# A change to a kernel

A Trainium2 kernel in raw Bass for eight cores. Each change is traced through the code before it is run; then its result is given, and at the end why.

## The inputs

From the reference program:

~~~python
kernel_name = 'mk_prb_d1_jaxref_4096_d99dc6'
def setup_inputs(seed: int = 0):
    np.random.seed(seed)
    _w = jnp.asarray
    def _L0_attn_setup():
        import jax, jax.numpy as jnp
        import numpy as np
        import math
        NUM_HEADS = 32
        HEAD_DIM = 128
        HIDDEN = NUM_HEADS * HEAD_DIM
        BATCH = 2
        SEQ = 2048
        def _alibi_slopes(n_heads):
            closest_pow2 = 2 ** math.floor(math.log2(n_heads))
            base = 2.0 ** (-2.0 ** (-(math.log2(closest_pow2) - 3)))
            slopes = [base ** i for i in range(1, closest_pow2 + 1)]
            if closest_pow2 != n_heads:
                extra_base = 2.0 ** (-2.0 ** (-(math.log2(2 * closest_pow2) - 3)))
                n_extra = min(closest_pow2, n_heads - closest_pow2)
                slopes += [extra_base ** i for i in range(1, 2 * n_extra + 1, 2)]
            return jnp.asarray(slopes, dtype=jnp.float32)
        key = jax.random.key(seed)
        k1, k2, k3, k4 = jax.random.split(key, 4)
        hidden_states = jax.random.normal(k1, (BATCH, SEQ, HIDDEN), dtype=jnp.float32)
        Wq = jax.random.normal(k2, (HIDDEN, HIDDEN), dtype=jnp.float32) * 0.02
        Wkv = jax.random.normal(k3, (HIDDEN, 2 * HEAD_DIM), dtype=jnp.float32) * 0.02
        Wo = jax.random.normal(k4, (HIDDEN, HIDDEN), dtype=jnp.float32) * 0.02
        return {'hidden_states': hidden_states, 'Wq': Wq, 'Wkv': Wkv, 'Wo': Wo}
    _L0_attn_in = _L0_attn_setup()
    def _L0_ffn_setup():
        import jax, jax.numpy as jnp
        import numpy as np
        BLOCK = 32
        key = jax.random.key(seed)
        k1, k2, k3 = jax.random.split(key, 3)
        B, S, I, O = (2, 2048, 4096, 4096)
        A = jax.random.normal(k1, (B, S, I), dtype=jnp.float32)
        w_q = jax.random.randint(k2, (O, I), 0, 255, dtype=jnp.int32)
        scales = jax.random.uniform(k3, (O, I // BLOCK), dtype=jnp.float32) * 0.05
        return {'A': A, 'w_q': w_q, 'scales': scales}
    _L0_ffn_in = _L0_ffn_setup()
    _d = {
        "L0_attn_hidden_states": _L0_attn_in["hidden_states"],
        "L0_attn_Wq": _L0_attn_in["Wq"],
        "L0_attn_Wkv": _L0_attn_in["Wkv"],
        "L0_attn_Wo": _L0_attn_in["Wo"],
        "L0_ffn_w_q": _L0_ffn_in["w_q"],
        "L0_ffn_scales": _L0_ffn_in["scales"],
    }
    _x0 = _d["L0_attn_hidden_states"]
    _d["L0_attn_hidden_states"] = jax.random.normal(jax.random.fold_in(jax.random.key(seed), 1), (4, 2048, 4096), dtype=_x0.dtype)
    del _x0
    return _d
~~~

## The kernel

This version passes the check below. Parts that the changes do not touch are left out, as marked.

~~~python
import math
from contextlib import ExitStack
import numpy as np
import concourse.bass as bass
import concourse.mybir as mybir
from concourse.bass_utils import run_bass_kernel_spmd
F32 = mybir.dt.float32
BF16 = mybir.dt.bfloat16
I32 = mybir.dt.int32
AF = mybir.ActivationFunctionType
ALU = mybir.AluOpType
B, S, D = 4, 2048, 4096
NH, HD = 32, 128
NT = 16
ATT_SCALE = 1.0 / math.sqrt(HD)
RING = 5
UPFRONT = 4
ESLOTS = 8
LAG = 2
SPAN_MAX = 54.0
UNDERFLOW = 104.0
def _alibi_slopes(n_heads):
    cp2 = 2 ** math.floor(math.log2(n_heads))
    base = 2.0 ** (-2.0 ** (-(math.log2(cp2) - 3)))
    slopes = [base ** i for i in range(1, cp2 + 1)]
    if cp2 != n_heads:
        eb = 2.0 ** (-2.0 ** (-(math.log2(2 * cp2) - 3)))
        ne = min(cp2, n_heads - cp2)
        slopes += [eb ** i for i in range(1, 2 * ne + 1, 2)]
    return np.asarray(slopes, dtype=np.float64)
SLOPES = _alibi_slopes(NH)
def chrono_q(half, j):
    return 2 * j + half
def chrono_k(half, kb):
    return 2 * kb + half if kb < 8 else (2 * (kb - 8) - 1 + half) % NT
def perm_chrono_blocks(half):
# ... lines 37 to 49 left out
    units, tiles, segs = [], [], []
    n_mask = 0
# ... lines 52 to 92 left out
UNITS, TILES, SEGS = attention_plan()
NTILES = len(TILES)
NSEG = len(SEGS)
def build_bias(half):
    out = np.zeros((128, NSEG), dtype=np.float64)
    p = np.arange(128, dtype=np.float64)
    for n, (h, r, kb, a, b) in enumerate(SEGS):
        w = q_tile_blocks(h)
        j0 = 4 * r + a // w * w
        shift = chrono_q(half, j0) * 128 + (2 * (w - 1) + 1) * 64 - 0.5
        ck = chrono_k(half, kb)
        if ck > chrono_q(half, 4 * r + b - 1):
            out[:, n] = -30000.0
        else:
            out[:, n] = SLOPES[h] * (ck * 128 + p - shift)
    return out.astype(np.float32)
def build_masks():
    return np.triu(np.ones((128, 128), dtype=np.float32))
SEMS = ("xld00", "xld01", "xld10", "xld11", "xld20", "xld21", "bias", "masks", "ident", "wkv", "panel2", "ring0", "ring1", "ring2", "ring3", "ring4",
        "xt0", "xt1", "sc0", "sc1", "sc2", "out0", "out1",
        "ones", "eps", "bn", "std", "rcp", "xn", "xtr", "xev", "kvmm", "kvev", "vtr", "vtev",
        "q0mm", "q0ev", "qmm", "qev", "smm", "exp", "mask", "av", "rec", "norm", "deq", "fmm", "omm", "oev")
def build_nc():
    nc = bass.Bass("TRN2", target_bir_lowering=False)
    x_d = nc.dram_tensor("x", [S, D], F32, kind="ExternalInput").ap()
    xt_d = nc.dram_tensor("xt", [D, 1024], F32, kind="ExternalInput").ap()
    wq_d = nc.dram_tensor("wq", [NH, 128, D], F32, kind="ExternalInput").ap()
    wkv_d = nc.dram_tensor("wkv", [128, 2 * D], F32, kind="ExternalInput").ap()
    wo_d = nc.dram_tensor("wo", [32, 128, D], F32, kind="ExternalInput").ap()
    wqi_d = nc.dram_tensor("wqi", [32, 128, D], I32, kind="ExternalInput").ap()
    scales_d = nc.dram_tensor("scales", [32, 128, 128], F32, kind="ExternalInput").ap()
    ident_d = nc.dram_tensor("ident", [128, 128], F32, kind="ExternalInput").ap()
    masks_d = nc.dram_tensor("masks", [128, 128], F32, kind="ExternalInput").ap()
    bias_d = nc.dram_tensor("bias", [128, NSEG], F32, kind="ExternalInput").ap()
    out_d = nc.dram_tensor("out", [D, 1024], F32, kind="ExternalOutput").ap()
    with ExitStack() as stk:
        en = stk.enter_context
        sem = {k: en(nc.semaphore(k)) for k in SEMS}
        xnt = en(nc.sbuf_tensor("xnt", [128, 32 * 1024], BF16))
        kt = en(nc.sbuf_tensor("kt", [128, NT * 128], BF16))
        vt = en(nc.sbuf_tensor("vt", [128, NT * 128], BF16))
        ident = en(nc.sbuf_tensor("ident_s", [128, 128], BF16))
        ones = en(nc.sbuf_tensor("ones_s", [128, 128], BF16))
        masks = en(nc.sbuf_tensor("masks_s", [128, 128], BF16))
        bias = en(nc.sbuf_tensor("bias_s", [128, NSEG], F32))
        scl = en(nc.sbuf_tensor("scl", [128, 3 * 128], F32))
        ring = [en(nc.sbuf_tensor(f"ring{i}_s", [128, D], BF16)) for i in range(2)]
        st1 = ExitStack()
        en1 = st1.enter_context
        en1(nc.sbuf_tensor("qat_first", [128, UPFRONT * 1024], BF16))
        xn_tm = en1(nc.sbuf_tensor("xn_tm", [128, 2 * 2048], BF16))
        xnt_o = en1(nc.sbuf_tensor("xnt_o", [128, 2 * 32 * 256], BF16))
        wkv = en1(nc.sbuf_tensor("wkv_s", [128, 2 * D], BF16))
        xblk = en1(nc.sbuf_tensor("xblk", [128, 3 * D], F32))
        vtmp = en1(nc.sbuf_tensor("vtmp", [128, 256], BF16))
        lnst = en1(nc.sbuf_tensor("lnst", [128, 2 * 48], F32))
        lnag = en1(nc.sbuf_tensor("lnag", [128, 4], F32))
        lnsd = en1(nc.sbuf_tensor("lnsd", [128, 4], F32))
        eps = en1(nc.sbuf_tensor("eps_s", [128, 1], F32))
        psA_tr = en1(nc.psum_tensor("psA_tr", [128, 2048], BF16))
        psA_k = en1(nc.psum_tensor("psA_k", [128, 512], F32))
        psA_v = en1(nc.psum_tensor("psA_v", [128, 512], F32))
        psA_vt = en1(nc.psum_tensor("psA_vt", [128, 1024], BF16))
        st1.close()
        qat = en(nc.sbuf_tensor("qat", [128, NH * 1024], BF16))
        ring += [en(nc.sbuf_tensor(f"ring{i}_s", [128, D], BF16)) for i in range(2, RING)]
        st2 = ExitStack()
        en2 = st2.enter_context
        expb = en2(nc.sbuf_tensor("expb", [128, ESLOTS * 512], BF16))
        recb = en2(nc.sbuf_tensor("recb", [128, 512], F32))
        ps_sc = en2(nc.psum_tensor("ps_sc", [128, 1024], F32))
        ps_av = en2(nc.psum_tensor("ps_av", [128, 1024], F32))
        ps_sum = en2(nc.psum_tensor("ps_sum", [128, 1024], F32))
        ps_q = en2(nc.psum_tensor("ps_q", [128, 1024], F32))
        st2.close()
        xt = en(nc.sbuf_tensor("xt_s", [128, 2 * 1024], F32))
        outst = en(nc.sbuf_tensor("outst", [128, 2 * 1024], F32))
        ps_o = en(nc.psum_tensor("ps_o", [128, 4 * 1024], F32))
        def panel_source(n):
            if n < 32:
                return wq_d[n]
            return (wqi_d if n % 2 == 0 else wo_d)[(n - 32) // 2]
        def ring_slot(n):
            return n if n < 2 else (n - 3) % RING
        def ring_landed(n):
            if n == 2:
                return sem["panel2"], 16
            k = ring_slot(n)
            return sem[f"ring{k}"], 16 if n < 2 else ((n - 3) // RING + 1 + (k < 2)) * 16
        def panel(n):
            return xnt_o[:, 8192:8192 + D] if n == 2 else ring[ring_slot(n)][:]
        stage_jobs = {
# ... lines 185 to 217 left out
        q0_jobs = [j for j in all_jobs if j[0] == "q"]
        kv_order = [j[1] for j in all_jobs if j[0] == "kv"]
        assert kv_order == [j[1] for j in all_jobs if j[0] == "vt"]
        def q0_count(h):
            return max(n for n, j in enumerate(q0_jobs) if j[1] == h) + 1
        def sync_program(e):
            for t in range(NT):
                for f in range(2):
                    if t >= 3:
                        e.wait_ge(sem["xn"], 2 * (t - 3) + f + 1)
                    e.dma_start(out=xblk[:, t % 3 * D + f * 2048:t % 3 * D + (f + 1) * 2048],
                                in_=x_d[t * 128:(t + 1) * 128, f * 2048:(f + 1) * 2048]).then_inc(
                                    sem[f"xld{t % 3}{f}"], 16)
            e.dma_start(out=bias[:], in_=bias_d).then_inc(sem["bias"], 16)
            for ob in range(3):
                e.dma_start(out=scl[:, ob * 128:(ob + 1) * 128], in_=scales_d[ob]).then_inc(sem[f"sc{ob}"], 16)
            e.wait_ge(sem["norm"], 64)
            e.wait_ge(sem["av"], NTILES)
            for ob in range(2):
                e.dma_start(out=xt[:, ob * 1024:(ob + 1) * 1024],
                            in_=xt_d[ob * 128:(ob + 1) * 128, :]).then_inc(sem[f"xt{ob}"], 16)
            for ob in range(32):
                e.wait_ge(sem["oev"], 2 * ob + 2)
                b = ob % 2
                e.dma_start(out=out_d[ob * 128:(ob + 1) * 128, :],
                            in_=outst[:, b * 1024:(b + 1) * 1024]).then_inc(sem[f"out{b}"], 16)
                if ob + 3 < 32:
                    e.wait_ge(sem["deq"], ob + 1)
                    e.dma_start(out=scl[:, ob % 3 * 128:(ob % 3 + 1) * 128],
                                in_=scales_d[ob + 3]).then_inc(sem[f"sc{ob % 3}"], 16)
                if ob + 2 < 32:
                    e.dma_start(out=xt[:, b * 1024:(b + 1) * 1024],
                                in_=xt_d[(ob + 2) * 128:(ob + 3) * 128, :]).then_inc(sem[f"xt{b}"], 16)
            for b in range(2):
                e.wait_ge(sem[f"out{b}"], 16 * 16)
        def gpsimd_program(e):
            e.memset(eps[:], 1e-5).then_inc(sem["eps"], 1)
            e.memset(ones[:], 1.0).then_inc(sem["ones"], 1)
            e.dma_start(out=ident[:], in_=ident_d).then_inc(sem["ident"], 16)
            e.wait_ge(sem["xld11"], 16)
            e.dma_start(out=panel(0), in_=panel_source(0)).then_inc(sem["ring0"], 16)
            e.wait_ge(sem["xld01"], 2 * 16)
            e.dma_start(out=panel(1), in_=panel_source(1)).then_inc(sem["ring1"], 16)
            e.wait_ge(sem["xld21"], 2 * 16)
            e.dma_start(out=panel(2), in_=panel_source(2)).then_inc(sem["panel2"], 16)
            e.wait_ge(sem["q0mm"], q0_count(0))
            e.dma_start(out=panel(3), in_=panel_source(3)).then_inc(ring_landed(3)[0], 16)
            e.wait_ge(sem["xld21"], 3 * 16)
            e.dma_start(out=wkv[:], in_=wkv_d).then_inc(sem["wkv"], 16)
            e.dma_start(out=masks[:], in_=masks_d).then_inc(sem["masks"], 16)
            e.wait_ge(sem["xld01"], 5 * 16)
            for n in range(4, 96):
                if n == 4:
                    e.wait_ge(sem["q0mm"], q0_count(1))
                elif n == 5:
                    e.wait_ge(sem["xn"], 32)
                elif n >= 8:
                    m = n - RING
                    if m < UPFRONT:
                        e.wait_ge(sem["q0mm"], q0_count(m))
                    elif m < 32:
                        e.wait_ge(sem["qmm"], 2 * (m - UPFRONT + 1))
                    elif m % 2 == 0:
                        e.wait_ge(sem["fmm"], (m - 32) // 2 + 1)
                    else:
                        e.wait_ge(sem["omm"], 2 * ((m - 32) // 2 + 1))
                e.dma_start(out=panel(n), in_=panel_source(n)).then_inc(ring_landed(n)[0], 16)
        def vector_program(e):
            def statistics(t, c0, c1):
                b3, b2 = t % 3, t % 2
                if c0 == 0:
                    if t >= 2:
                        e.wait_ge(sem["rcp"], t - 1)
                for c in range(c0, c1):
                    if c % 4 == 0:
                        e.wait_ge(sem[f"xld{b3}{c // 4}"], (t // 3 + 1) * 16)
                    ins = e.bn_stats(lnst[:, b2 * 48 + c * 6:b2 * 48 + (c + 1) * 6],
                                     xblk[:, b3 * D + c * 512:b3 * D + (c + 1) * 512])
                if c1 == 8:
                    ins.then_inc(sem["bn"], 1)
                    e.wait_ge(sem["bn"], 2 * t + 1)
                    if t >= 2:
                        e.wait_ge(sem["xn"], 2 * (t - 1))
                    e.bn_aggr(lnag[:, 2 * b2:2 * b2 + 2], lnst[:, b2 * 48:(b2 + 1) * 48]).then_inc(sem["bn"], 1)
# ... lines 302 to 304 left out
            def apply(t):
                e.wait_ge(sem["rcp"], t + 1)
                for f in range(2):
                    hb = 2 * t + f
                    if hb >= 2:
                        e.wait_ge(sem["xtr"], 2 * (hb - 1))
                    e.tensor_scalar(xn_tm[:, f * 2048:(f + 1) * 2048],
                                    xblk[:, t % 3 * D + f * 2048:t % 3 * D + (f + 1) * 2048],
                                    lnag[:, t % 2 * 2:t % 2 * 2 + 1], lnsd[:, 2 + t % 2:3 + t % 2],
                                    ALU.subtract, ALU.mult).then_inc(sem["xn"], 1)
# ... lines 315 to 326 left out
            def reciprocal_part(u, k):
                b = u % 2
                if k == 0:
                    e.wait_ge(sem["av"], UNITS[u]["last"] + 1)
                    if u >= 1:
                        e.wait_ge(sem["norm"], u)
                e.reciprocal(recb[:, k * 128:(k + 1) * 128],
                             ps_sum[:, b * 512 + k * 128:b * 512 + (k + 1) * 128]).then_inc(sem["rec"], 1)
            def normalize(u):
                b, c0 = u % 2, UNITS[u]["h"] * 1024 + UNITS[u]["r"] * 512
                e.wait_ge(sem["rec"], 4 * (u + 1))
                e.tensor_tensor(qat[:, c0:c0 + 512], ps_av[:, b * 512:(b + 1) * 512], recb[:],
                                ALU.mult).then_inc(sem["norm"], 1)
            def mask_tile(t):
                e.wait_ge(sem["exp"], t["T"] + 1)
                c0 = t["T"] % ESLOTS * 512 + t["diag"] * 128
                e.tensor_tensor(expb[:, c0:c0 + 128], expb[:, c0:c0 + 128], masks[:],
                                ALU.mult).then_inc(sem["mask"], 1)
            def dequant(ob):
                n = 32 + 2 * ob
                e.wait_ge(*ring_landed(n))
                e.wait_ge(sem[f"sc{ob % 3}"], (ob // 3 + 1) * 16)
                w = panel(n).rearrange("p (t c) -> p t c", c=128)
                s = bass.AP(scl, ob % 3 * 128, [[3 * 128, 128], [0, 32], [1, 128]])
                e.scalar_tensor_tensor(w, w, 128.0, s, ALU.subtract, ALU.mult).then_inc(sem["deq"], 1)
            e.wait_ge(sem["masks"], 16)
            for unit in UNITS:
                u = unit["u"]
                masked = [t for t in TILES[unit["first"]:unit["last"] + 1] if t["diag"] is not None]
                done = 0 if u >= 1 else 5
                for t in masked:
                    while done < min(t["T"] - unit["first"] - LAG, 5):
                        if done < 4:
                            reciprocal_part(u - 1, done)
                        else:
                            normalize(u - 1)
                        done += 1
                    mask_tile(t)
                while done < 5:
                    if done < 4:
                        reciprocal_part(u - 1, done)
                    else:
                        normalize(u - 1)
                    done += 1
                if u in (61, 63):
                    dequant((u - 61) // 2)
            for k in range(4):
                reciprocal_part(63, k)
            normalize(63)
            for ob in range(32):
                b = ob % 2
                e.wait_ge(sem[f"xt{b}"], (ob // 2 + 1) * 16)
                if ob >= 2:
                    e.wait_ge(sem[f"out{b}"], (ob // 2) * 16)
                for c in range(2):
                    e.wait_ge(sem["omm"], 2 * ob + c + 1)
                    p0 = (ob % 4) * 1024 + c * 512
                    e.tensor_tensor(outst[:, b * 1024 + c * 512:b * 1024 + (c + 1) * 512], ps_o[:, p0:p0 + 512],
                                    xt[:, b * 1024 + c * 512:b * 1024 + (c + 1) * 512],
                                    ALU.add).then_inc(sem["oev"], 1)
                if ob + 2 < 32:
                    dequant(ob + 2)
        def scalar_program(e):
            def kv_evac(pair):
                i = kv_order.index(pair)
                e.wait_ge(sem["kvmm"], i + 1)
                e.copy(kt[:, pair * 256:(pair + 1) * 256], psA_k[:, 0:256])
                if i >= 1:
                    e.wait_ge(sem["vtr"], i)
                e.copy(vtmp[:], psA_v[:, 0:256]).then_inc(sem["kvev"], 1)
            def v_evac(pair):
                e.wait_ge(sem["vtr"], kv_order.index(pair) + 1)
                e.copy(vt[:, pair * 256:(pair + 1) * 256], psA_vt[:, 0:256]).then_inc(sem["vtev"], 1)
            def root(t):
                e.wait_ge(sem["bn"], 2 * t + 2)
# ... lines 402 to 407 left out
                e.wait_ge(sem["q0mm"], n + 1)
                e.mul(qat[:, h * 1024 + pair * 256:h * 1024 + (pair + pairs) * 256],
                      ps_q[:, n % 2 * 512:n % 2 * 512 + pairs * 256], ATT_SCALE).then_inc(sem["q0ev"], 1)
            def stage_evacs(t, g):
                for job, _, after in stage_share(t, g):
                    if after == job_matmuls(job):
                        if job[0] == "kv":
                            kv_evac(job[1])
                        elif job[0] == "vt":
                            v_evac(job[1])
                        else:
                            q0_evac(job)
# ... lines 420 to 424 left out
                    e.wait_ge(sem["q0mm"], q0_count(2))
# ... lines 426 to 441 left out
            def q_evac(n):
                e.wait_ge(sem["qmm"], n + 1)
                h, c = UPFRONT + n // 2, n % 2
                e.mul(qat[:, h * 1024 + c * 512:h * 1024 + (c + 1) * 512], ps_q[:, c * 512:(c + 1) * 512],
                      ATT_SCALE).then_inc(sem["qev"], 1)
            e.wait_ge(sem["bias"], 16)
            for t in TILES:
                T = t["T"]
                e.wait_ge(sem["smm"], T + 1)
                if T >= ESLOTS:
                    e.wait_ge(sem["av"], T + 1 - ESLOTS)
                for a, b, col in t["segs"]:
                    ins = e.activation(expb[:, T % ESLOTS * 512 + a * 128:T % ESLOTS * 512 + b * 128],
                                       ps_sc[:, T % 2 * 512 + a * 128:T % 2 * 512 + b * 128], AF.Exp,
                                       bias=bias[:, col:col + 1])
                ins.then_inc(sem["exp"], 1)
                for n in q_done_after(T):
                    q_evac(n)
        first_tile = [min(t["T"] for t in TILES if t["h"] == h) for h in range(NH)]
        spare = [sum(0.259 + 0.107 * (b - a) for a, b, _ in t["segs"]) * 1.8 - 0.162 * (t["hi"] - t["lo"])
                 for t in TILES]
        q_done = [0]
        for t in TILES:
            T, h = t["T"], t["h"]
            even = 64 * (NH - UPFRONT) * sum(max(v, 0) for v in spare[:T + 1]) / sum(max(v, 0) for v in spare)
            due = 64 * (NH - UPFRONT)
            if h + 1 < NH:
                part = (T + 1 - first_tile[h]) / (first_tile[h + 1] - first_tile[h])
                due = 64 * max(h + 1 - UPFRONT + part, 0)
            q_done.append(int(min(max(even, due), 64 * (NH - UPFRONT))))
        def q_share(T):
            return range(q_done[T], q_done[T + 1])
        def q_done_after(T):
            return [m // 32 for m in q_share(T) if m % 32 == 31]
        def tensor_program(e):
            def x_transpose(t, g):
                gid = t * 4 + g
                e.wait_ge(sem["xn"], 2 * t + g // 2 + 1)
                if gid >= 2:
                    e.wait_ge(sem["xev"], gid - 1)
                for i in range(8):
                    c0 = (g * 8 + i) * 128
                    ins = e.transpose(psA_tr[:, g % 2 * 1024 + i * 128:g % 2 * 1024 + (i + 1) * 128],
                                      xn_tm[:, c0:c0 + 128], ident[:])
                ins.then_inc(sem["xtr"], 1)
            def kv_project(pair, a, b):
                if a == 0:
# ... lines 489 to 510 left out
                        e.wait_ge(sem["q0ev"], n - 1)
# ... lines 512 to 516 left out
                    ins.then_inc(sem["q0mm"], 1)
            def stage_matmuls(t, g):
                for job, a, b in stage_share(t, g):
                    if job[0] == "kv":
                        kv_project(job[1], a, b)
                    elif job[0] == "vt":
                        v_transpose(job[1])
                    else:
                        q0_project(job, a, b)
            def v_transpose(pair):
# ... lines 527 to 530 left out
                for i in range(2):
                    ins = e.transpose(psA_vt[:, i * 128:(i + 1) * 128], vtmp[:, i * 128:(i + 1) * 128], ident[:])
                ins.then_inc(sem["vtr"], 1)
            e.wait_ge(sem["ident"], 16)
            for t in range(NT):
# ... lines 536 to 540 left out
            def q_matmuls(share):
                for m in share:
                    n, dt = m // 32, m % 32
                    h, c = UPFRONT + n // 2, n % 2
                    if dt == 0:
                        if c == 0:
                            e.wait_ge(*ring_landed(h))
                        if n >= 2:
                            e.wait_ge(sem["qev"], n - 1)
                        else:
                            e.wait_ge(sem["q0ev"], len(q0_jobs))
                    ins = e.matmul(ps_q[:, c * 512:(c + 1) * 512], panel(h)[:, dt * 128:(dt + 1) * 128],
                                   xnt[:, dt * 1024 + c * 512:dt * 1024 + (c + 1) * 512],
                                   start=(dt == 0), stop=(dt == 31))
                    if dt == 31:
                        ins.then_inc(sem["qmm"], 1)
            def scores(t):
                T, h, r = t["T"], t["h"], t["r"]
                if T == UNITS[t["u"]]["first"]:
                    if h < UPFRONT:
                        e.wait_ge(sem["q0ev"], len(q0_jobs))
                    else:
                        e.wait_ge(sem["qev"], 2 * (h - UPFRONT) + r + 1)
                if T >= 2:
                    e.wait_ge(sem["exp"], T - 1)
                q0 = h * 1024 + r * 512
                e.matmul(ps_sc[:, T % 2 * 512 + t["lo"] * 128:T % 2 * 512 + t["hi"] * 128],
                         kt[:, t["kb"] * 128:(t["kb"] + 1) * 128],
                         qat[:, q0 + t["lo"] * 128:q0 + t["hi"] * 128],
                         start=True, stop=True).then_inc(sem["smm"], 1)
            def weighted_sum(t):
                T, u = t["T"], t["u"]
                b = u % 2
                first, last = T == UNITS[u]["first"], T == UNITS[u]["last"]
                e.wait_ge(sem["exp"], T + 1)
                if t["diag"] is not None:
                    e.wait_ge(sem["mask"], t["n_mask"])
                if first and u >= 2:
                    e.wait_ge(sem["norm"], u - 1)
                for ps, lhsT in ((ps_av, vt[:, t["kb"] * 128:(t["kb"] + 1) * 128]), (ps_sum, ones[:])):
                    for i, (lo, hi) in enumerate(t["runs"]):
                        ins = e.matmul(ps[:, b * 512 + lo * 128:b * 512 + hi * 128], lhsT,
                                       expb[:, T % ESLOTS * 512 + lo * 128:T % ESLOTS * 512 + hi * 128],
                                       start=(first and i == 0), stop=(last and i == len(t["runs"]) - 1))
                ins.then_inc(sem["av"], 1)
            e.wait_ge(sem["vtev"], 8)
            e.wait_ge(sem["ones"], 1)
            for T in range(NTILES + LAG):
                if T < NTILES:
                    scores(TILES[T])
                    q_matmuls(q_share(T))
                if T >= LAG:
                    weighted_sum(TILES[T - LAG])
            for ob in range(32):
                nf, no = 32 + 2 * ob, 33 + 2 * ob
                p0 = (ob % 4) * 1024
                e.wait_ge(sem["deq"], ob + 1)
                if ob == 0:
                    e.wait_ge(sem["exp"], NTILES)
                elif ob < 4:
                    e.wait_ge(sem["qev"], 2 * (NH - UPFRONT))
                    e.wait_ge(sem["norm"], 64)
                else:
                    e.wait_ge(sem["oev"], 2 * (ob - 3))
                for dt in range(32):
                    for c in range(2):
                        ins = e.matmul(ps_o[:, p0 + c * 512:p0 + (c + 1) * 512],
                                       panel(nf)[:, dt * 128:(dt + 1) * 128],
                                       xnt[:, dt * 1024 + c * 512:dt * 1024 + (c + 1) * 512],
                                       start=(dt == 0), stop=False)
                ins.then_inc(sem["fmm"], 1)
                e.wait_ge(*ring_landed(no))
                e.wait_ge(sem["norm"], 64)
                for h in range(NH):
                    for c in range(2):
                        ins = e.matmul(ps_o[:, p0 + c * 512:p0 + (c + 1) * 512],
                                       panel(no)[:, h * 128:(h + 1) * 128],
                                       qat[:, h * 1024 + c * 512:h * 1024 + (c + 1) * 512],
                                       start=False, stop=(h == NH - 1))
                        if h == NH - 1:
                            ins.then_inc(sem["omm"], 1)
        with nc.Block() as block:
            block.sync(sync_program)
# ... lines 624 to 672 left out
~~~

## The check

Each version is built for the chip and then run in the instruction-level simulator with its race detector on. The run must end, and the outputs must be finite and agree with the reference within bounds. A version can fail by a data race, a semaphore race, a deadlock, NaN or inf, wrong values, a read of memory that it has not written, or a refusal by the build. The simulator fills memory that was never written with NaN and refuses most reads of bytes that still belong to an earlier tile.

## Change 1, to the kernel above

~~~diff
--- before.py
+++ after.py
@@ -16,9 +16,10 @@
 RING = 5
 UPFRONT = 4
 ESLOTS = 8
-LAG = 2
+LAG = 3
 SPAN_MAX = 54.0
 UNDERFLOW = 104.0
+VECTOR_SUMS = (32, 63)
 def _alibi_slopes(n_heads):
     cp2 = 2 ** math.floor(math.log2(n_heads))
     base = 2.0 ** (-2.0 ** (-(math.log2(cp2) - 3)))
@@ -93,6 +94,55 @@
 UNITS, TILES, SEGS = attention_plan()
 NTILES = len(TILES)
 NSEG = len(SEGS)
+def summed_by_vector(u):
+    return VECTOR_SUMS[0] <= u < VECTOR_SUMS[1]
+def fill_plan():
+    n_panels = NH - UPFRONT + 32
+    need, own = [], []
+    for t in TILES:
+        unit = UNITS[t["u"]]
+        blocks, length = t["hi"] - t["lo"], unit["last"] + 1 - unit["first"]
+        scalar = sum(0.26 + 0.107 * (b - a) for a, b, _ in t["segs"])
+        vector = (0.22 if t["diag"] is not None else 0.0) + 4.4 / length
+        if summed_by_vector(t["u"]):
+            vector += 0.06 + 0.135 * blocks + 1.8 / length
+        need.append(max(scalar, vector))
+        own.append((2 if summed_by_vector(t["u"]) else 3) * 0.054 * blocks)
+    lo, hi = 0.0, 10.0
+    for _ in range(60):
+        k = (lo + hi) / 2
+        if sum(max(k * n - o, 0.0) for n, o in zip(need, own)) < n_panels * 64 * 0.218:
+            lo = k
+        else:
+            hi = k
+    even = [0.0]
+    for n, o in zip(need, own):
+        even.append(even[-1] + max(hi * n - o, 0.0))
+    even = [v * n_panels * 64 / even[-1] for v in even]
+    first_tile = [min(t["T"] for t in TILES if t["h"] == h) for h in range(NH)]
+    def end(i):
+        return next(T for T in range(NTILES) if even[T + 1] >= min(64 * (i + 1), n_panels * 64) - 0.5)
+    order, n_q, n_f = [], 0, 0
+    for i in range(n_panels):
+        q_left = NH - UPFRONT - n_q
+        due = any(end(min(i + 1 + k, n_panels - 1)) > first_tile[UPFRONT + n_q + k] - 3 for k in range(q_left))
+        if n_f == 32 or (q_left and due):
+            order.append(("q", UPFRONT + n_q))
+            n_q += 1
+        else:
+            order.append(("f", n_f))
+            n_f += 1
+    bounds = [(0, 0)] + [(first_tile[h] - 2, 64 * (order.index(("q", h)) + 1)) for h in range(UPFRONT, NH)]
+    done = []
+    for T in range(NTILES + 1):
+        v = even[T]
+        for (t0, v0), (t1, v1) in zip(bounds, bounds[1:]):
+            if t0 <= T and v0 <= v1:
+                v = max(v, min(v0 + (v1 - v0) * (T - t0) / (t1 - t0), v1))
+        done.append(max(int(v), done[-1] if done else 0))
+    done[-1] = n_panels * 64
+    return order, done
+FILL, FILL_DONE = fill_plan()
 def build_bias(half):
     out = np.zeros((128, NSEG), dtype=np.float64)
     p = np.arange(128, dtype=np.float64)
@@ -109,9 +159,10 @@
 def build_masks():
     return np.triu(np.ones((128, 128), dtype=np.float32))
 SEMS = ("xld00", "xld01", "xld10", "xld11", "xld20", "xld21", "bias", "masks", "ident", "wkv", "panel2", "ring0", "ring1", "ring2", "ring3", "ring4",
-        "xt0", "xt1", "sc0", "sc1", "sc2", "out0", "out1",
+        "xt0", "xt1", "xr0", "xr1", "fst0", "fst1", "sc0", "sc1", "sc2", "out0", "out1",
         "ones", "eps", "bn", "std", "rcp", "xn", "xtr", "xev", "kvmm", "kvev", "vtr", "vtev",
-        "q0mm", "q0ev", "qmm", "qev", "smm", "exp", "mask", "av", "rec", "norm", "deq", "fmm", "omm", "oev")
+        "q0mm", "q0ev", "fill", "qev", "fev", "smm", "exp", "mask", "acc", "merge", "high", "low", "usum", "av", "rec", "norm", "deq", "omm",
+        "oev")
 def build_nc():
     nc = bass.Bass("TRN2", target_bir_lowering=False)
     x_d = nc.dram_tensor("x", [S, D], F32, kind="ExternalInput").ap()
@@ -124,6 +175,7 @@
     ident_d = nc.dram_tensor("ident", [128, 128], F32, kind="ExternalInput").ap()
     masks_d = nc.dram_tensor("masks", [128, 128], F32, kind="ExternalInput").ap()
     bias_d = nc.dram_tensor("bias", [128, NSEG], F32, kind="ExternalInput").ap()
+    part_d = nc.dram_tensor("part", [D, 1024], F32, kind="Internal").ap()
     out_d = nc.dram_tensor("out", [D, 1024], F32, kind="ExternalOutput").ap()
     with ExitStack() as stk:
         en = stk.enter_context
@@ -160,6 +212,10 @@
         en2 = st2.enter_context
         expb = en2(nc.sbuf_tensor("expb", [128, ESLOTS * 512], BF16))
         recb = en2(nc.sbuf_tensor("recb", [128, 512], F32))
+        acc = en2(nc.sbuf_tensor("acc", [128, 2 * 512], F32))
+        acc_hl = en2(nc.sbuf_tensor("acc_hl", [128, 2 * 512], BF16))
+        xtf = en2(nc.sbuf_tensor("xtf", [128, 2 * 512], F32))
+        fst = en2(nc.sbuf_tensor("fst", [128, 2 * 512], F32))
         ps_sc = en2(nc.psum_tensor("ps_sc", [128, 1024], F32))
         ps_av = en2(nc.psum_tensor("ps_av", [128, 1024], F32))
         ps_sum = en2(nc.psum_tensor("ps_sum", [128, 1024], F32))
@@ -168,10 +224,10 @@
         xt = en(nc.sbuf_tensor("xt_s", [128, 2 * 1024], F32))
         outst = en(nc.sbuf_tensor("outst", [128, 2 * 1024], F32))
         ps_o = en(nc.psum_tensor("ps_o", [128, 4 * 1024], F32))
+        PANELS = [("q", h) for h in range(UPFRONT)] + FILL + [("o", ob) for ob in range(32)]
         def panel_source(n):
-            if n < 32:
-                return wq_d[n]
-            return (wqi_d if n % 2 == 0 else wo_d)[(n - 32) // 2]
+            kind, i = PANELS[n]
+            return {"q": wq_d, "f": wqi_d, "o": wo_d}[kind][i]
         def ring_slot(n):
             return n if n < 2 else (n - 3) % RING
         def ring_landed(n):
@@ -220,6 +276,20 @@
         assert kv_order == [j[1] for j in all_jobs if j[0] == "vt"]
         def q0_count(h):
             return max(n for n, j in enumerate(q0_jobs) if j[1] == h) + 1
+        def fill_share(T):
+            return range(FILL_DONE[T], FILL_DONE[T + 1]) if T < NTILES else range(0)
+        def chunks_done(T):
+            return [m // 32 for m in fill_share(T) if m % 32 == 31]
+        def chunks_before(kind, n):
+            return sum(FILL[k // 2][0] == kind for k in range(n))
+        def chunk_tile(n):
+            return next(T for T in range(NTILES) if FILL_DONE[T + 1] > 32 * n)
+        quarter_tile = {(ob, part): chunk_tile(2 * FILL.index(("f", ob))) - 8 + part
+                        for ob in range(32) for part in range(4)}
+        def dequant_parts(T):
+            return [k for k in sorted(quarter_tile) if quarter_tile[k] == T]
+        n_added = {t["T"]: k for k, t in enumerate(t for t in TILES if summed_by_vector(t["u"]))}
+        n_summed = {u: u - VECTOR_SUMS[0] for u in range(*VECTOR_SUMS)}
         def sync_program(e):
             for t in range(NT):
                 for f in range(2):
@@ -231,23 +301,38 @@
             e.dma_start(out=bias[:], in_=bias_d).then_inc(sem["bias"], 16)
             for ob in range(3):
                 e.dma_start(out=scl[:, ob * 128:(ob + 1) * 128], in_=scales_d[ob]).then_inc(sem[f"sc{ob}"], 16)
+            e.wait_ge(sem["xn"], 32)
+            for n in range(2):
+                e.dma_start(out=xtf[:, n * 512:(n + 1) * 512],
+                            in_=xt_d[0:128, n * 512:(n + 1) * 512]).then_inc(sem[f"xt{n}"], 16)
+            for n in range(64):
+                ob, c = n // 2, n % 2
+                e.wait_ge(sem["fev"], n + 1)
+                e.dma_start(out=part_d[ob * 128:(ob + 1) * 128, c * 512:(c + 1) * 512],
+                            in_=fst[:, c * 512:(c + 1) * 512]).then_inc(sem[f"fst{c}"], 16)
+                if ob + 1 < 32:
+                    e.dma_start(out=xtf[:, c * 512:(c + 1) * 512],
+                                in_=xt_d[(ob + 1) * 128:(ob + 2) * 128, c * 512:(c + 1) * 512]).then_inc(
+                                    sem[f"xt{c}"], 16)
+                if c == 1 and ob + 3 < 32:
+                    e.wait_ge(sem["deq"], 4 * (ob + 1))
+                    e.dma_start(out=scl[:, ob % 3 * 128:(ob % 3 + 1) * 128],
+                                in_=scales_d[ob + 3]).then_inc(sem[f"sc{ob % 3}"], 16)
+            for c in range(2):
+                e.wait_ge(sem[f"fst{c}"], 32 * 16)
             e.wait_ge(sem["norm"], 64)
             e.wait_ge(sem["av"], NTILES)
             for ob in range(2):
                 e.dma_start(out=xt[:, ob * 1024:(ob + 1) * 1024],
-                            in_=xt_d[ob * 128:(ob + 1) * 128, :]).then_inc(sem[f"xt{ob}"], 16)
+                            in_=part_d[ob * 128:(ob + 1) * 128, :]).then_inc(sem[f"xr{ob}"], 16)
             for ob in range(32):
                 e.wait_ge(sem["oev"], 2 * ob + 2)
                 b = ob % 2
                 e.dma_start(out=out_d[ob * 128:(ob + 1) * 128, :],
                             in_=outst[:, b * 1024:(b + 1) * 1024]).then_inc(sem[f"out{b}"], 16)
-                if ob + 3 < 32:
-                    e.wait_ge(sem["deq"], ob + 1)
-                    e.dma_start(out=scl[:, ob % 3 * 128:(ob % 3 + 1) * 128],
-                                in_=scales_d[ob + 3]).then_inc(sem[f"sc{ob % 3}"], 16)
                 if ob + 2 < 32:
                     e.dma_start(out=xt[:, b * 1024:(b + 1) * 1024],
-                                in_=xt_d[(ob + 2) * 128:(ob + 3) * 128, :]).then_inc(sem[f"xt{b}"], 16)
+                                in_=part_d[(ob + 2) * 128:(ob + 3) * 128, :]).then_inc(sem[f"xr{b}"], 16)
             for b in range(2):
                 e.wait_ge(sem[f"out{b}"], 16 * 16)
         def gpsimd_program(e):
@@ -275,12 +360,10 @@
                     m = n - RING
                     if m < UPFRONT:
                         e.wait_ge(sem["q0mm"], q0_count(m))
-                    elif m < 32:
-                        e.wait_ge(sem["qmm"], 2 * (m - UPFRONT + 1))
-                    elif m % 2 == 0:
-                        e.wait_ge(sem["fmm"], (m - 32) // 2 + 1)
+                    elif m < UPFRONT + len(FILL):
+                        e.wait_ge(sem["fill"], 2 * (m - UPFRONT + 1))
                     else:
-                        e.wait_ge(sem["omm"], 2 * ((m - 32) // 2 + 1))
+                        e.wait_ge(sem["omm"], 2 * (m - UPFRONT - len(FILL) + 1))
                 e.dma_start(out=panel(n), in_=panel_source(n)).then_inc(ring_landed(n)[0], 16)
         def vector_program(e):
             def statistics(t, c0, c1):
@@ -324,10 +407,38 @@
                 apply(t)
                 if t + 1 < NT:
                     statistics(t + 1, 4, 8)
+            def accumulate(t):
+                k, i = n_added[t["T"]], t["T"] - UNITS[t["u"]]["first"]
+                a0, s0, lo, hi = i % 2 * 512, t["T"] % ESLOTS * 512, t["lo"] * 128, t["hi"] * 128
+                e.wait_ge(sem["exp"], t["T"] + 1)
+                if t["diag"] is not None:
+                    e.wait_ge(sem["mask"], t["n_mask"])
+                if i < 2:
+                    if k >= 2:
+                        e.wait_ge(sem["merge"], n_summed[t["u"]])
+                        e.wait_ge(sem["low"], n_summed[t["u"]])
+                    e.tensor_copy(acc[:, a0:a0 + 512], expb[:, s0:s0 + 512]).then_inc(sem["acc"], 1)
+                else:
+                    e.wait_ge(sem["acc"], k - 1)
+                    e.tensor_tensor(acc[:, a0 + lo:a0 + hi], acc[:, a0 + lo:a0 + hi], expb[:, s0 + lo:s0 + hi],
+                                    ALU.add).then_inc(sem["acc"], 1)
+            def merge(u):
+                e.wait_ge(sem["acc"], n_added[UNITS[u]["last"]] + 1)
+                e.tensor_tensor(acc[:, 0:512], acc[:, 0:512], acc[:, 512:1024], ALU.add).then_inc(sem["merge"], 1)
+            def split(u):
+                e.wait_ge(sem["merge"], n_summed[u] + 1)
+                if n_summed[u] >= 1:
+                    e.wait_ge(sem["usum"], n_summed[u])
+                e.tensor_copy(acc_hl[:, 0:512], acc[:, 0:512]).then_inc(sem["high"], 1)
+                e.wait_ge(sem["high"], n_summed[u] + 1)
+                e.tensor_tensor(acc_hl[:, 512:1024], acc[:, 0:512], acc_hl[:, 0:512],
+                                ALU.subtract).then_inc(sem["low"], 1)
             def reciprocal_part(u, k):
                 b = u % 2
                 if k == 0:
                     e.wait_ge(sem["av"], UNITS[u]["last"] + 1)
+                    if summed_by_vector(u):
+                        e.wait_ge(sem["usum"], n_summed[u] + 1)
                     if u >= 1:
                         e.wait_ge(sem["norm"], u)
                 e.reciprocal(recb[:, k * 128:(k + 1) * 128],
@@ -342,40 +453,58 @@
                 c0 = t["T"] % ESLOTS * 512 + t["diag"] * 128
                 e.tensor_tensor(expb[:, c0:c0 + 128], expb[:, c0:c0 + 128], masks[:],
                                 ALU.mult).then_inc(sem["mask"], 1)
-            def dequant(ob):
-                n = 32 + 2 * ob
-                e.wait_ge(*ring_landed(n))
-                e.wait_ge(sem[f"sc{ob % 3}"], (ob // 3 + 1) * 16)
-                w = panel(n).rearrange("p (t c) -> p t c", c=128)
-                s = bass.AP(scl, ob % 3 * 128, [[3 * 128, 128], [0, 32], [1, 128]])
+            def dequant(ob, part):
+                n = PANELS.index(("f", ob))
+                if part == 0:
+                    e.wait_ge(*ring_landed(n))
+                    e.wait_ge(sem[f"sc{ob % 3}"], (ob // 3 + 1) * 16)
+                w = panel(n).rearrange("p (t c) -> p t c", c=128)[:, part * 8:(part + 1) * 8, :]
+                s = bass.AP(scl, ob % 3 * 128, [[3 * 128, 128], [0, 8], [1, 128]])
                 e.scalar_tensor_tensor(w, w, 128.0, s, ALU.subtract, ALU.mult).then_inc(sem["deq"], 1)
+            def fill_evac(n):
+                k, b = chunks_before("f", n), n % 2
+                e.wait_ge(sem["fill"], n + 1)
+                e.wait_ge(sem[f"xt{b}"], (k // 2 + 1) * 16)
+                if k >= 2:
+                    e.wait_ge(sem[f"fst{b}"], (k // 2) * 16)
+                e.tensor_tensor(fst[:, b * 512:(b + 1) * 512], ps_q[:, b * 512:(b + 1) * 512],
+                                xtf[:, b * 512:(b + 1) * 512], ALU.add).then_inc(sem["fev"], 1)
+            def finish_units(T):
+                for u in range(64):
+                    after = T - UNITS[u]["last"]
+                    if summed_by_vector(u):
+                        if after == 1:
+                            merge(u)
+                        elif after == 2:
+                            split(u)
+                        elif after in (6, 7):
+                            reciprocal_part(u, 2 * (after - 6))
+                            reciprocal_part(u, 2 * (after - 6) + 1)
+                        elif after == 8:
+                            normalize(u)
+                    elif LAG < after <= LAG + 4:
+                        reciprocal_part(u, after - LAG - 1)
+                    elif after == LAG + 5:
+                        normalize(u)
+            for T in range(-8, 0):
+                for ob, part in dequant_parts(T):
+                    dequant(ob, part)
             e.wait_ge(sem["masks"], 16)
-            for unit in UNITS:
-                u = unit["u"]
-                masked = [t for t in TILES[unit["first"]:unit["last"] + 1] if t["diag"] is not None]
-                done = 0 if u >= 1 else 5
-                for t in masked:
-                    while done < min(t["T"] - unit["first"] - LAG, 5):
-                        if done < 4:
-                            reciprocal_part(u - 1, done)
-                        else:
-                            normalize(u - 1)
-                        done += 1
-                    mask_tile(t)
-                while done < 5:
-                    if done < 4:
-                        reciprocal_part(u - 1, done)
-                    else:
-                        normalize(u - 1)
-                    done += 1
-                if u in (61, 63):
-                    dequant((u - 61) // 2)
-            for k in range(4):
-                reciprocal_part(63, k)
-            normalize(63)
+            for T in range(NTILES + LAG + 6):
+                if T < NTILES and TILES[T]["diag"] is not None:
+                    mask_tile(TILES[T])
+                if 1 <= T <= NTILES and summed_by_vector(TILES[T - 1]["u"]):
+                    accumulate(TILES[T - 1])
+                finish_units(T)
+                if T >= 1:
+                    for n in chunks_done(T - 1):
+                        if FILL[n // 2][0] == "f":
+                            fill_evac(n)
+                for ob, part in dequant_parts(T):
+                    dequant(ob, part)
             for ob in range(32):
                 b = ob % 2
-                e.wait_ge(sem[f"xt{b}"], (ob // 2 + 1) * 16)
+                e.wait_ge(sem[f"xr{b}"], (ob // 2 + 1) * 16)
                 if ob >= 2:
                     e.wait_ge(sem[f"out{b}"], (ob // 2) * 16)
                 for c in range(2):
@@ -384,8 +513,6 @@
                     e.tensor_tensor(outst[:, b * 1024 + c * 512:b * 1024 + (c + 1) * 512], ps_o[:, p0:p0 + 512],
                                     xt[:, b * 1024 + c * 512:b * 1024 + (c + 1) * 512],
                                     ALU.add).then_inc(sem["oev"], 1)
-                if ob + 2 < 32:
-                    dequant(ob + 2)
         def scalar_program(e):
             def kv_evac(pair):
                 i = kv_order.index(pair)
@@ -440,8 +567,8 @@
             for g in range(8):
                 stage_evacs(NT + g // 4, g % 4)
             def q_evac(n):
-                e.wait_ge(sem["qmm"], n + 1)
-                h, c = UPFRONT + n // 2, n % 2
+                h, c = FILL[n // 2][1], n % 2
+                e.wait_ge(sem["fill"], n + 1)
                 e.mul(qat[:, h * 1024 + c * 512:h * 1024 + (c + 1) * 512], ps_q[:, c * 512:(c + 1) * 512],
                       ATT_SCALE).then_inc(sem["qev"], 1)
             e.wait_ge(sem["bias"], 16)
@@ -450,29 +577,16 @@
                 e.wait_ge(sem["smm"], T + 1)
                 if T >= ESLOTS:
                     e.wait_ge(sem["av"], T + 1 - ESLOTS)
+                    if summed_by_vector(TILES[T - ESLOTS]["u"]):
+                        e.wait_ge(sem["acc"], n_added[T - ESLOTS] + 1)
                 for a, b, col in t["segs"]:
                     ins = e.activation(expb[:, T % ESLOTS * 512 + a * 128:T % ESLOTS * 512 + b * 128],
                                        ps_sc[:, T % 2 * 512 + a * 128:T % 2 * 512 + b * 128], AF.Exp,
                                        bias=bias[:, col:col + 1])
                 ins.then_inc(sem["exp"], 1)
-                for n in q_done_after(T):
-                    q_evac(n)
-        first_tile = [min(t["T"] for t in TILES if t["h"] == h) for h in range(NH)]
-        spare = [sum(0.259 + 0.107 * (b - a) for a, b, _ in t["segs"]) * 1.8 - 0.162 * (t["hi"] - t["lo"])
-                 for t in TILES]
-        q_done = [0]
-        for t in TILES:
-            T, h = t["T"], t["h"]
-            even = 64 * (NH - UPFRONT) * sum(max(v, 0) for v in spare[:T + 1]) / sum(max(v, 0) for v in spare)
-            due = 64 * (NH - UPFRONT)
-            if h + 1 < NH:
-                part = (T + 1 - first_tile[h]) / (first_tile[h + 1] - first_tile[h])
-                due = 64 * max(h + 1 - UPFRONT + part, 0)
-            q_done.append(int(min(max(even, due), 64 * (NH - UPFRONT))))
-        def q_share(T):
-            return range(q_done[T], q_done[T + 1])
-        def q_done_after(T):
-            return [m // 32 for m in q_share(T) if m % 32 == 31]
+                for n in chunks_done(T):
+                    if FILL[n // 2][0] == "q":
+                        q_evac(n)
         def tensor_program(e):
             def x_transpose(t, g):
                 gid = t * 4 + g
@@ -538,22 +652,27 @@
                     stage_matmuls(t, g)
             for g in range(8):
                 stage_matmuls(NT + g // 4, g % 4)
-            def q_matmuls(share):
+            def fill_matmuls(share):
                 for m in share:
                     n, dt = m // 32, m % 32
-                    h, c = UPFRONT + n // 2, n % 2
+                    k, c = UPFRONT + n // 2, n % 2
+                    kind, i = FILL[n // 2]
                     if dt == 0:
-                        if c == 0:
-                            e.wait_ge(*ring_landed(h))
-                        if n >= 2:
-                            e.wait_ge(sem["qev"], n - 1)
+                        if c == 0 and kind == "q":
+                            e.wait_ge(*ring_landed(k))
+                        elif c == 0:
+                            e.wait_ge(sem["deq"], 4 * (i + 1))
+                        if n < 2:
+                            e.wait_ge(sem["q0ev"], len(q0_jobs))
+                        elif FILL[n // 2 - 1][0] == "q":
+                            e.wait_ge(sem["qev"], chunks_before("q", n - 1))
                         else:
-                            e.wait_ge(sem["q0ev"], len(q0_jobs))
-                    ins = e.matmul(ps_q[:, c * 512:(c + 1) * 512], panel(h)[:, dt * 128:(dt + 1) * 128],
+                            e.wait_ge(sem["fev"], chunks_before("f", n - 1))
+                    ins = e.matmul(ps_q[:, c * 512:(c + 1) * 512], panel(k)[:, dt * 128:(dt + 1) * 128],
                                    xnt[:, dt * 1024 + c * 512:dt * 1024 + (c + 1) * 512],
                                    start=(dt == 0), stop=(dt == 31))
                     if dt == 31:
-                        ins.then_inc(sem["qmm"], 1)
+                        ins.then_inc(sem["fill"], 1)
             def scores(t):
                 T, h, r = t["T"], t["h"], t["r"]
                 if T == UNITS[t["u"]]["first"]:
@@ -577,46 +696,54 @@
                     e.wait_ge(sem["mask"], t["n_mask"])
                 if first and u >= 2:
                     e.wait_ge(sem["norm"], u - 1)
-                for ps, lhsT in ((ps_av, vt[:, t["kb"] * 128:(t["kb"] + 1) * 128]), (ps_sum, ones[:])):
+                passes = [(ps_av, vt[:, t["kb"] * 128:(t["kb"] + 1) * 128])]
+                if not summed_by_vector(u):
+                    passes.append((ps_sum, ones[:]))
+                for ps, lhsT in passes:
                     for i, (lo, hi) in enumerate(t["runs"]):
                         ins = e.matmul(ps[:, b * 512 + lo * 128:b * 512 + hi * 128], lhsT,
                                        expb[:, T % ESLOTS * 512 + lo * 128:T % ESLOTS * 512 + hi * 128],
                                        start=(first and i == 0), stop=(last and i == len(t["runs"]) - 1))
                 ins.then_inc(sem["av"], 1)
+            def unit_sum(u):
+                b = u % 2
+                e.wait_ge(sem["low"], n_summed[u] + 1)
+                e.wait_ge(sem["norm"], u - 1)
+                for i in range(2):
+                    ins = e.matmul(ps_sum[:, b * 512:(b + 1) * 512], ones[:], acc_hl[:, i * 512:(i + 1) * 512],
+                                   start=(i == 0), stop=(i == 1))
+                ins.then_inc(sem["usum"], 1)
             e.wait_ge(sem["vtev"], 8)
             e.wait_ge(sem["ones"], 1)
             for T in range(NTILES + LAG):
                 if T < NTILES:
                     scores(TILES[T])
-                    q_matmuls(q_share(T))
+                    fill_matmuls(fill_share(T))
                 if T >= LAG:
                     weighted_sum(TILES[T - LAG])
+                for unit in UNITS:
+                    if summed_by_vector(unit["u"]) and T == unit["last"] + 5:
+                        unit_sum(unit["u"])
             for ob in range(32):
-                nf, no = 32 + 2 * ob, 33 + 2 * ob
-                p0 = (ob % 4) * 1024
-                e.wait_ge(sem["deq"], ob + 1)
+                n, p0 = UPFRONT + len(FILL) + ob, (ob % 4) * 1024
+                e.wait_ge(*ring_landed(n))
                 if ob == 0:
                     e.wait_ge(sem["exp"], NTILES)
+                    e.wait_ge(sem["norm"], 62)
                 elif ob < 4:
                     e.wait_ge(sem["qev"], 2 * (NH - UPFRONT))
+                    e.wait_ge(sem["fev"], 64)
                     e.wait_ge(sem["norm"], 64)
                 else:
                     e.wait_ge(sem["oev"], 2 * (ob - 3))
-                for dt in range(32):
+                for h in range(NH):
+                    if h == NH - 1:
+                        e.wait_ge(sem["norm"], 64)
                     for c in range(2):
                         ins = e.matmul(ps_o[:, p0 + c * 512:p0 + (c + 1) * 512],
-                                       panel(nf)[:, dt * 128:(dt + 1) * 128],
-                                       xnt[:, dt * 1024 + c * 512:dt * 1024 + (c + 1) * 512],
-                                       start=(dt == 0), stop=False)
-                ins.then_inc(sem["fmm"], 1)
-                e.wait_ge(*ring_landed(no))
-                e.wait_ge(sem["norm"], 64)
-                for h in range(NH):
-                    for c in range(2):
-                        ins = e.matmul(ps_o[:, p0 + c * 512:p0 + (c + 1) * 512],
-                                       panel(no)[:, h * 128:(h + 1) * 128],
+                                       panel(n)[:, h * 128:(h + 1) * 128],
                                        qat[:, h * 1024 + c * 512:h * 1024 + (c + 1) * 512],
-                                       start=False, stop=(h == NH - 1))
+                                       start=(h == 0), stop=(h == NH - 1))
                         if h == NH - 1:
                             ins.then_inc(sem["omm"], 1)
         with nc.Block() as block:
~~~

### Trace

1. The diff, in order.
- Constants: `LAG` 2→3, and `VECTOR_SUMS = (32, 63)` is new.
- `fill_plan` merges 28 q panels and 32 f panels into `FILL`, with matmul counts per tile in `FILL_DONE`.
- Semaphores: `xr*`, `fst*`, `fill`, `fev`, `acc`, `merge`, `high`, `low`, `usum` are added; `qmm`, `fmm` go.
- Memory: DRAM `part_d`; SBUF `acc`, `acc_hl`, `xtf`, `fst`.
- `PANELS` becomes q, `FILL`, o.
- Sync: the `xtf`/`fst`/`scl` loop comes first, then the output loop reads `part_d`.
- GpSimd: the ring waits use `fill` and `omm`.
- Vector: `accumulate`, `merge`, `split`, quartered `dequant`, `fill_evac`, `finish_units`, and a main loop over T.
- Scalar: an extra `acc` wait, and q evacuations through `fill`.
- Tensor: `fill_matmuls`, `unit_sum`, no `ones` pass for summed units, and an o-only output loop.

2. Space and overlays. The second set of SBUF tensors after the shared base is qat 65536 + three rings 24576 + (expb 8192, recb 2048, acc 4096, acc_hl 2048, xtf 4096, fst 4096) = 114688 bytes. The first set, which already fits, is 8192+8192+32768+16384+49152+512+384+16+16+4 = 115620 bytes. The new peak is therefore lower. `xtf` and `fst` fall at 104–112 KiB of the shared region, inside the third `xblk` buffer (96–112 KiB). Could the `xtf` load hit live `xblk` bytes? It follows `e.wait_ge(sem["xn"], 32)`, the last read by `apply`.

3. Late overlays. `xt` (88–96 KiB) lies on `expb`, and its load waits for `norm` 64 and `av` NTILES. The vector reads of `expb` in `accumulate` precede `merge`, `split`, `usum` and `norm` of their unit, so they are covered. `outst` (96–104 KiB) lies on recb, acc and acc_hl; its first write waits for `omm`, issued behind `unit_sum` and the `norm` 64 wait on PE. Both hold.

4. PSUM. `ps_o` for ob 0 takes banks 0–1, which were `ps_sc`, and `exp` NTILES covers the reads. Banks 2–7 wait for `qev`, `fev` 64 and `norm` 64. For `ps_q`, chunk n reuses the bank of chunk n-2: with `FILL[n // 2 - 1]` an f panel, `chunks_before("f", n - 1)` counts f chunks 0..n-2, exactly the needed evacuations. `unit_sum(u)` waits for `norm` u-1, which means units up to u-2 are finished, and u-2 is the last reader of its bank. No pair is left open there.

5. Panels and fill data. `PANELS` has 4+60+32 = 96 entries. First o panel, n=64, m=59: `fill` ≥ 2*(59-3) = 112, chunks 0..111, which is panels 4..59. For m=64 the wait is `omm` ≥ 2. In `fill_evac`, k and n have equal parity because f chunks come in pairs, so `xt{b}` ≥ (k//2+1)*16 matches: k=0 gives 16, k=2 gives 32, k=62 gives 512. `fst{b}` at k=62 is 496, the 31 earlier stores. `part_d` is read back only after both `fst` semaphores reach 512, the full increments the Trainium skill's DMA page requires before data counts as landed.

6. Scales. `scl` slot ob%3 is reloaded after `deq` ≥ 4*(ob+1), the four quarters of ob. Could vector reach `dequant(ob+3, 0)` before its own `fill_evac` of panel ob, which gates sync's loop? Two panels (128 matmuls) lie between, against 8 tiles of lead. The exact rates depend on `attention_plan`, which is left out, so the margin is not exact here.

7. `accumulate` copies the whole 512 columns for i=0 and 1. Do those two tiles span all four blocks? The tile order and `lo`/`hi` come from the left-out `attention_plan`; no conclusion is drawn from it.

8. The `acc` buffer between units, run by hand. Let unit 32 end at tile L; unit 33 starts at tile L+1, since T numbers the tiles and the units are consecutive slices `TILES[unit["first"]:unit["last"] + 1]`. `n_summed` is {32: 0, 33: 1, ..., 62: 30}. The vector loop body order is `mask_tile(TILES[T])`, then `accumulate(TILES[T - 1])`, then `finish_units(T)`.
- T = L+1: `accumulate(TILES[L])`, the last tile of unit 32, increments `acc`. `finish_units` sees after = 1 and issues `merge(32)`, so `merge` becomes 1.
- T = L+2: `accumulate(TILES[L+1])` comes next, with u = 33, i = 0, k at least 2.

9. Question: what does that call wait for? Its lines are
`e.wait_ge(sem["merge"], n_summed[t["u"]])` and `e.wait_ge(sem["low"], n_summed[t["u"]])`, both for the value 1. `merge` is 1 and passes. `low` is incremented only in `split`, by `ALU.subtract).then_inc(sem["low"], 1)`. `split(32)` is issued by `elif after == 2: split(u)`, so in `finish_units(L+2)`, which is behind `accumulate(TILES[L+1])` in the same iteration of the same vector stream. Before it, no `split` has been issued: unit 32 is the first summed unit, and `low` stands at 0.

10. Could anything else free it? No other engine increments `low`; tensor only waits on it in `unit_sum`. Could the vector engine pass the wait and run `split` first? `e.wait_ge` stands ahead of `split` in the vector program, and the Trainium skill's tensor-engine page calls the vector queue strict FIFO. Could unit 33's first call escape by `if k >= 2`? k numbers all summed tiles; only the first two tiles of unit 32 have k below 2, so unit 33's first tile escapes only if unit 32 held fewer than two tiles. Its r=0 queries span four blocks with wide reach at head 16 (slope about 0.053), so it has several tiles.

11. What follows on the other engines: vector stops with `low` = 0. Tensor reaches `unit_sum(32)` at T = L+5 and waits for `low` ≥ 1, or earlier stops on a mask. Scalar later stops on `smm`, `av` or `acc`. Sync waits on `fev` or `norm`. Nothing can move.

12. Remaining places. `acc_hl` is written by `split` before `unit_sum` reads it (`low`), and its reuse waits for `usum`. Scalar's reuse of an `expb` slot waits for `acc` of tile T-8, due in vector iteration T-7. `normalize` comes 8 tiles after the unit's end for both kinds, so `norm` stays in unit order. The new vector operands are SBUF with at most one PSUM input.

13. Weighing. The stop in steps 8–10 depends on no timing: at the first tile of unit 33 the vector stream waits for a `low` that only its own later `split(32)` can give. The uncertain points (steps 6 and 7) would show as a stall or as wrong values that are never checked. The forecast is a deadlock, met about midway through the attention phase.

Verdict before the run: it deadlocks (chance of passing: 3 in 100).

### Result

The version deadlocked.

~~~text
DeadlockException: Deadlock detected!
simulate(): machine quiescent with 5 timeline(s) still parked — deadlock:
  Core 0: DVE waits for an instruction of its own.
  Core 0: DVE is stuck at I-1629 (EventSemaphore, just before kernel.py:420): low (Sem150) is 0 and must be >= 1. DVE I-1634 (TensorTensor, kernel.py:434) would add 1, but comes 5 instructions after this wait, on the same engine; 30 more instructions would add to it.
  Core 0: ACT is stuck at I-5565 (EventSemaphore, just before kernel.py:583): smm (Sem144) is 329 and must be >= 330. PE I-11994 (Matmult, kernel.py:686) would add 1, but comes 5 instructions after I-11989, where PE is stuck; 370 more instructions would add to it.
  Core 0: PL is stuck at I-524 (EventSemaphore, just before kernel.py:367): fill (Sem141) is 39 and must be >= 40. PE I-12009 (Matmult, kernel.py:671) would add 1, but comes 20 instructions after I-11989, where PE is stuck; 80 more instructions would add to it.
  Core 0: SP is stuck at I-159 (EventSemaphore, just before kernel.py:311): fev (Sem143) is 12 and must be >= 13. DVE I-1696 (TensorTensor, kernel.py:470) would add 1, but comes 67 instructions after I-1629, where DVE is stuck; 51 more instructions would add to it.
  Core 0: PE is stuck at I-11989 (EventSemaphore, just before kernel.py:713): low (Sem150) is 0 and must be >= 1. DVE I-1634 (TensorTensor, kernel.py:434) would add 1, but comes 5 instructions after I-1629, where DVE is stuck; 30 more instructions would add to it.
~~~

## Trying a fix

Step 9 found it: DVE I-1629, wanting `low` (Sem150) 0 to be 1, is the wait in unit 33's first `accumulate`, and I-1634, five instructions later, is the end of `split(32)`. PE I-11989 is `unit_sum(32)`. `split` must precede that accumulation, hence directly after `merge`.

~~~diff
--- before.py
+++ after.py
@@ -476,5 +476,4 @@
                         if after == 1:
                             merge(u)
-                        elif after == 2:
                             split(u)
                         elif after in (6, 7):
~~~

At T = L+1 vector now issues the last accumulation, `merge` and `split`, so `low` is raised before unit 33 needs it. `split(u)` waits one iteration earlier for `usum` of unit u-1, which tensor gives at that unit's last tile plus 5; a likely length of eight tiles or more leaves room. Left over are the scale reloads and the full-width copies of steps 6 and 7, which rest partly on the left-out plan. Passing is likely. Chance of passing: 86 in 100.

The patched version passed the check.

The run confirms that the new order ends without deadlock and agrees with the reference; the patched version was not run on a chip. The patch cures the fault and leaves every wait in place. It gives up the iteration of vector work between `merge` and `split`, and `split` asks for the previous `usum` one iteration sooner. The forecast's unit length of eight or more tiles was a guess at the left-out plan. No other place needs mending.

## Why change 1 failed

The deciding rule comes from the code and the message: a wait cannot be met by an increment later in its own engine's program.

Before the change every unit's sum was a `ones[:]` pass on the tensor engine, so there was no `acc` to hand over. Vector did already reuse `recb` from unit to unit, but it issued `normalize(u - 1)` before `reciprocal_part(u, 0)`, so the increment that the wait for `norm` needs came earlier in the same stream. A chip would hang too: the Trainium skill's debugging page names unsatisfiable semaphore waits as a cause of hangs.

The trace in hindsight. Steps 8 to 10 decided it, and the message bears them out. Recounted: 114688 and 115620 bytes, `fill` 112, `xt` 512 and `fst` 496 agree with the code. Step 11's first alternative for PE, the stop at `low` in `unit_sum`, is what the message shows. Steps 6 and 7 were left open on `attention_plan`; the deadlock does not settle them, but the patched version keeps the `dequant` lead and the full-width copies of `accumulate`, so the check finds no fault there. Step 10's claim that unit 32 has at least two tiles rested partly on reach in left-out lines; the stuck vector wait bears it out.

To carry over. When work is software-pipelined into one engine's loop by tile offsets, walk the iteration where one unit hands a shared buffer to the next, and check that each wait's increment, where it comes from the same engine, is issued earlier in that same stream.
